# A change to a kernel

A Trainium2 kernel in raw Bass. Each change is traced through the code before it is run; then its result is given, and at the end why.

## The reference

~~~python
import numpy as np
import jax
import jax.numpy as jnp
def _softmax(x, axis=-1):
    return jax.nn.softmax(x, axis=axis)
def _gelu(x):
    return jax.nn.gelu(x, approximate=True)
def _silu(x):
    return jax.nn.silu(x)
def _sigmoid(x):
    return jax.nn.sigmoid(x)
def _layernorm(x, axis=-1, eps=1e-05):
    m = jnp.mean(x, axis=axis, keepdims=True)
    v = jnp.var(x, axis=axis, keepdims=True)
    return (x - m) / jnp.sqrt(v + eps)
def _scatter_add(tgt, idx, src, axis=0):
    return tgt.at[idx].add(src)
def _segment_sum(src, seg, n):
    return jax.ops.segment_sum(src, seg, n)
kernel_name = 'mk_macaron_d1_jaxref_r8_966a44'
def setup_inputs(seed: int=0):
    np.random.seed(seed)
    _w = jnp.asarray
    def _L0_attn_setup():
        import jax, jax.numpy as jnp
        import numpy as np
        HIDDEN = 256
        KEY_DIM = 256
        NUM_HEADS = 16
        EPS = 1e-05
        def rms_norm(x, w, eps=EPS):
            ms = jnp.mean(x * x, axis=-1, keepdims=True)
            return x * jax.lax.rsqrt(ms + eps) * w
        key = jax.random.key(seed)
        ks = jax.random.split(key, 6)
        bound = 1.0 / np.sqrt(HIDDEN)
        x = jax.random.normal(ks[0], (2, 256, HIDDEN), dtype=jnp.float32)
        rms_w = jnp.ones((HIDDEN,), dtype=jnp.float32)
        Wq = jax.random.uniform(ks[1], (HIDDEN, KEY_DIM), jnp.float32, -bound, bound)
        Wk = jax.random.uniform(ks[2], (HIDDEN, KEY_DIM), jnp.float32, -bound, bound)
        Wv = jax.random.uniform(ks[3], (HIDDEN, KEY_DIM), jnp.float32, -bound, bound)
        Wo = jax.random.uniform(ks[4], (KEY_DIM, HIDDEN), jnp.float32, -bound, bound)
        return {'x': x, 'rms_w': rms_w, 'Wq': Wq, 'Wk': Wk, 'Wv': Wv, 'Wo': Wo}
    _L0_attn_in = _L0_attn_setup()
    def _L0_ffn_setup():
        import jax, jax.numpy as jnp
        import numpy as np
        B, S, D, FF, E = (4, 256, 256, 1024, 2)
        key = jax.random.key(seed)
        k0, k1, k2, k3, k4 = jax.random.split(key, 5)
        s = 0.02
        return {'hidden_states': jax.random.normal(k0, (B, S, D), jnp.float32), 'gate_w': jax.random.normal(k1, (E, D), jnp.float32) * s, 'w_gate': jax.random.normal(k2, (E, FF, D), jnp.float32) * s, 'w_up': jax.random.normal(k3, (E, FF, D), jnp.float32) * s, 'w_down': jax.random.normal(k4, (E, D, FF), jnp.float32) * s}
    _L0_ffn_in = _L0_ffn_setup()
    _d = {'L0_attn_x': _L0_attn_in['x'], 'L0_attn_rms_w': _L0_attn_in['rms_w'], 'L0_attn_Wq': _L0_attn_in['Wq'], 'L0_attn_Wk': _L0_attn_in['Wk'], 'L0_attn_Wv': _L0_attn_in['Wv'], 'L0_attn_Wo': _L0_attn_in['Wo'], 'L0_ffn_gate_w': _L0_ffn_in['gate_w'], 'L0_ffn_w_gate': _L0_ffn_in['w_gate'], 'L0_ffn_w_up': _L0_ffn_in['w_up'], 'L0_ffn_w_down': _L0_ffn_in['w_down']}
    _x0 = _d['L0_attn_x']
    _d['L0_attn_x'] = jax.random.normal(jax.random.fold_in(jax.random.key(seed), 1), (8, 512, 256), dtype=_x0.dtype)
    del _x0
    return _d
def reference(L0_attn_x, L0_attn_rms_w, L0_attn_Wq, L0_attn_Wk, L0_attn_Wv, L0_attn_Wo, L0_ffn_gate_w, L0_ffn_w_gate, L0_ffn_w_up, L0_ffn_w_down):
    def _L0_attn_ref(x, rms_w, Wq, Wk, Wv, Wo):
        import jax, jax.numpy as jnp
        import numpy as np
        HIDDEN = 256
        KEY_DIM = 256
        NUM_HEADS = 16
        EPS = 1e-05
        def rms_norm(x, w, eps=EPS):
            ms = jnp.mean(x * x, axis=-1, keepdims=True)
            return x * jax.lax.rsqrt(ms + eps) * w
        B, S, _ = x.shape
        residual = x
        xn = rms_norm(x, rms_w)
        q = (xn @ Wq).reshape(B, S, NUM_HEADS, KEY_DIM // NUM_HEADS)
        k = (xn @ Wk).reshape(B, S, NUM_HEADS, KEY_DIM // NUM_HEADS)
        v = (xn @ Wv).reshape(B, S, NUM_HEADS, KEY_DIM // NUM_HEADS)
        scale = 1.0 / jnp.sqrt(jnp.float32(KEY_DIM))
        scores = jnp.einsum('bshd,bthd->bhst', q, k) * scale
        causal = jnp.tril(jnp.ones((S, S), dtype=bool))
        scores = jnp.where(causal[None, None], scores, -jnp.inf)
        probs = jax.nn.softmax(scores, axis=-1)
        out = jnp.einsum('bhst,bthd->bshd', probs, v).reshape(B, S, KEY_DIM)
        return out @ Wo + residual
    def _L0_ffn_ref(hidden_states, gate_w, w_gate, w_up, w_down):
        import jax, jax.numpy as jnp
        import numpy as np
        B, S, D, FF, E = (4, 256, 256, 1024, 2)
        b, s, d = hidden_states.shape
        x = hidden_states.reshape(-1, d)
        logits = x @ gate_w.T
        probs = jax.nn.softmax(logits.astype(jnp.float32), axis=-1)
        sel = jnp.argmax(probs, axis=-1)
        top_w = jnp.take_along_axis(probs, sel[:, None], axis=-1)
        onehot = jax.nn.one_hot(sel, gate_w.shape[0], dtype=x.dtype)
        g = jnp.einsum('td,efd->etf', x, w_gate)
        u = jnp.einsum('td,efd->etf', x, w_up)
        h = jax.nn.silu(g) * u
        y = jnp.einsum('etf,edf->etd', h, w_down)
        out = jnp.einsum('etd,te->td', y, onehot * top_w)
        return out.reshape(b, s, d)
    x = L0_attn_x
    x = x + 0.5 * _L0_ffn_ref(_layernorm(x, axis=-1), L0_ffn_gate_w, L0_ffn_w_gate, L0_ffn_w_up, L0_ffn_w_down)
    x = x + _L0_attn_ref(_layernorm(x, axis=-1), L0_attn_rms_w, L0_attn_Wq, L0_attn_Wk, L0_attn_Wv, L0_attn_Wo)
    x = x + 0.5 * _L0_ffn_ref(_layernorm(x, axis=-1), L0_ffn_gate_w, L0_ffn_w_gate, L0_ffn_w_up, L0_ffn_w_down)
    return x
_drawn_inputs = setup_inputs
def setup_inputs(seed=0):
    import zlib
    import numpy as np
    out = dict(_drawn_inputs(seed))
    spreads = {'L0_attn_rms_w': (1.0, 0.6)}
    factors = {'L0_attn_Wq': 8.0,
     'L0_attn_Wk': 8.0,
     'L0_attn_Wv': 2.836,
     'L0_attn_Wo': 2.777,
     'L0_ffn_gate_w': 5.196,
     'L0_ffn_w_gate': 3.817,
     'L0_ffn_w_up': 3.774,
     'L0_ffn_w_down': 3.773}
    for name, (base, spread) in spreads.items():
        noise = np.random.default_rng([zlib.crc32(name.encode()), seed]).standard_normal(out[name].shape)
        drawn = base * np.exp(spread * noise) if base else spread * noise
        out[name] = jnp.asarray(drawn.astype(out[name].dtype))
    for name, factor in factors.items():
        out[name] = (out[name] * factor).astype(out[name].dtype)
    return out
~~~

## The kernel

This version passes the check below. Parts that the changes do not touch are left out, as marked.

~~~python
from contextlib import ExitStack
import concourse.bass as bass
from concourse import mybir
F32 = mybir.dt.float32
F32R = mybir.dt.float32r
BF16 = mybir.dt.bfloat16
F16 = mybir.dt.float16
I32 = mybir.dt.int32
ALU = mybir.AluOpType
ACT = mybir.ActivationFunctionType
AX = mybir.AxisListType
P = 128
B, S, D = 8, 512, 256
E, FF = 2, 1024
H = 16
HD = D // H
T = S // P
KB = D // P
FB = FF // P
EPS = 1e-5
HUGE = 3e38
QPART = [0, 1, 0, 1]
KPART = [0, 0, 1, 1]
ROWS = HD * len(QPART)
MAX_ROWS = 3
MAX_AT_ROW = ROWS + 1
VW = 2 * HD + 1
HALVES = 2
HH = H // HALVES
GROUPS = 4
HG = H // GROUPS
PAIRS = HG // 2
ATTN_EXP = 5
MAX_SCALE = 2.0**15
TWO_SCALES = 2.0**113 * (1 + 0x7800 / 2**23)
WQ, WK, WV, WO = 0, D, 2 * D, 3 * D
QF = FB // 2
WE = 2 * 2 * KB * FF
DE = 2 * FB * D
XSCALE = 2.0**11
H_SCALE = 2.0**-54
PASSES = [[("first", 0)], [("first", 1)], [("first", 2), ("first", 3)], [("first", 4), ("first", 5)], [("second", 0)],
          [("second", 1)], [("first", 6)], [("first", 7), ("second", 2)], [("second", 3), ("second", 4)],
          [("second", 5)], [("second", 6)], [("second", 7)]]
ITEMS = [(n, i, what, b) for n, batches in enumerate(PASSES) for i, (what, b) in enumerate(batches)]
ITEM_OF = {(what, b): k for k, (n, i, what, b) in enumerate(ITEMS)}
SLOTS = [T * len(batches) + 1 for batches in PASSES]
ITEM_AT, SLOT_AT = [0], [0]
# ... lines 49 to 51 left out
UNITS = [(n, s, q) for n, slots in enumerate(SLOTS) for s in range(slots) for q in range(2)]
MAX_SLOTS = max(SLOTS)
PLACES = MAX_SLOTS * P
MAX_COUNT = 2**10
XBUFS = 6
ROUTES = 4
ONES_UNIT = 8
SPARE = [u for u, (n, s, q) in enumerate(UNITS) if q == 1 and n in (0, 1, len(PASSES) - 1)]
LAST_EARLY = max(u for u in SPARE if UNITS[u][0] < 2)
FIRST_LATE = min(u for u in SPARE if UNITS[u][0] >= 2)
S_FILLS = [[(0, 3, 0)], [(1, 3, 0)], [(0, 0, 0), (0, 2, 128)], [(1, 0, 0), (1, 2, 128)], [(0, 1, 0), (1, 1, 256)]]
ST_FILLS = [[(0, 0, 0)], [(1, 0, 0)], [(0, 1, 0), (0, 3, 384)], [(1, 1, 0), (1, 3, 384)], [(0, 2, 0), (1, 2, 256)]]
KINDS = len(S_FILLS)
FILLS = KINDS * PAIRS
PARTS = B * GROUPS
PROJ = [("q", 0), ("k", 0), ("v", 0), ("v", 1), ("q", 1), ("k", 1)]
NP = len(PROJ)
GU_PIECES, DOWN_PIECES = 8, 4
PIECES = GU_PIECES + DOWN_PIECES + KB
UNIT_POINTS = 6
SLOT_POINTS = 2 * UNIT_POINTS
PASS_AT = [SLOT_POINTS * at for at in SLOT_AT[:4]] + [336, 396, 462, 522, 630, 738, 798, 865]
PART_AT = 115
PART_POINTS = 21
FILL_POINTS = PART_POINTS / 10
LEAD = 33
PAIR_LAG = 9
NORM_AT = [-40, -39.5, -38.5, -36, -34, -32.4]
RESIDUAL_AT = -33
PROJ_AT = [-30.7, -28.2, -25.7, -23.2, -20.7, -18.2]
STORE_LAG = 1.0
QK_IN_AT = [-22, -16, -14, -14]
MAX_PARTS_AT = 21.5
ROW_MAX_AT = 24
SOFTMAX_AT = 31
PV_LAG = 3
ROW_MIN_LAG = 0.0
HID_LAG = 0.0
TANH_LAG = 0.0
EXP_LAG = 0.0
GATHER_LAG = 8
UPDATE_LAG = 16
OUT_AT = [122, 123.5, 125.5, 127.5]
ROUTE_STEPS = [("l_stats", 0, 0.0), ("l_stats", 1, 0.5), ("l_rstd", 0, 1.5), ("l_norm", 0, 4.0),
               ("l_split", 0, 6.0), ("l_dlogit", 0, 6.5), ("l_exp", 0, 10.5), ("l_prefix", 0, 11.0),
               ("l_pos", 0, 11.2), ("l_coef", 0, 13.0), ("l_scatter", 0, 14.5), ("l_load", 0, 19.0)]
START_AT = {("l_stats", 0): -60, ("l_stats", 1): -59.9, ("l_rstd", 0): -59.8, ("l_norm", 0): -59.7,
            ("l_split", 0): -59.6, ("l_dlogit", 0): -56.5, ("l_exp", 0): -56.4, ("l_prefix", 0): -55.9,
            ("l_pos", 0): -55.8, ("l_coef", 0): 20, ("l_scatter", 0): -55, ("l_load", 0): -54}
MAX_AT = [-59, -58, -57, -56, -55, -54, -53, -52, -51.2, -51, -46.8, -46.6]
SCALE_AT = [-50.5, 3.9, 23]
SPLIT_AT = [-50, -49, -48, -47, -46, 1.2, 2.2, 4, 5, 7, 13, 15, 26, 28]
def part_at(p, point):
    return PART_AT + PART_POINTS * p + point
def master():
    plan = []
    def put(at, *stage):
        plan.append((at, len(plan), stage))
    for u, (n, s, q) in enumerate(UNITS):
        p = PASS_AT[n] + SLOT_POINTS * s + UNIT_POINTS * q
        if s == 0 and q == 1:
            put(p, "flags", n)
        for kb in range(KB):
            put(p + kb, "gate", u, kb)
            put(p + 2 + kb, "up", u, kb)
            put(p + 10 + kb, "down", u, kb)
# ... lines 118 to 123 left out
    for k, (n, i, what, b) in enumerate(ITEMS):
        end = PASS_AT[n] + SLOT_POINTS * SLOTS[n] + 5.2 * i
        put(end + GATHER_LAG, "y_gather", k)
        at = end + UPDATE_LAG
        if what == "first":
            at = min(at, part_at(GROUPS * b, NORM_AT[0]) - 1)
        put(at, "x_update", k)
        at = PASS_AT[n] - LEAD - PAIR_LAG * (len(PASSES[n]) - 1 - i)
        if what == "second":
            at = max(at, part_at(GROUPS * b, OUT_AT[3] + 1))
        elif b >= 2:
            put(at - 8, "x_load", b)
        for stage, part, off in ROUTE_STEPS:
# ... lines 137 to 141 left out
    for w, at in enumerate(MAX_AT):
        put(at, "w_max", w)
    for k, at in enumerate(SCALE_AT):
# ... lines 145 to 149 left out
        first = GROUPS * b
# ... lines 151 to 177 left out
    def __init__(self, eng, sem):
        self.eng, self.sem, self.n = eng, sem, 0
    def __call__(self, ins):
        self.n += 1
        ins.then_inc(self.sem, 1)
        self.eng.wait_ge(self.sem, self.n)
def macaron(nc, x, rms_w, gate_w, w_gate, w_up, w_down, w_attn, out):
    with ExitStack() as ctx:
        def sb(name, shape, dt):
            return ctx.enter_context(nc.sbuf_tensor(name, shape, dt))
        def bank(name):
            return ctx.enter_context(nc.psum_tensor(name, [P, S], F32))
        def sem(name):
            return ctx.enter_context(nc.semaphore(name))
        def sems(name, n):
            return [sem(f"{name}{i}") for i in range(n)]
        w16 = sb("w16", [P, E * WE], F16)
# ... lines 195 to 197 left out
        x_buf = [sb(f"x_buf{n}", [P, T, D], F32) for n in range(XBUFS)]
        o_buf = sb("o_buf", [P, T, D], F32)
        xn_f = sb("xn_f", [P, T, D], F32)
        xs = sb("xs", [P, T, 2, D], F16)
        x_t = [sb(f"x_t{n}", [P, 2 * KB * PLACES], F16) for n in range(2)]
        ys = [sb(f"ys{n}", [P, D], F32) for n in range(2)]
        yt = [sb(f"yt{n}", [P, T, D], F32) for n in range(2)]
        xt_hi = sb("xt_hi", [P, KB, S], F32R)
        xt_lo = sb("xt_lo", [P, KB, S], F32R)
        hid = sb("hid", [P, 2, S], F32)
# ... lines 208 to 234 left out
        tmp_pool = sb("tmp_pool", [P, 2, T], F32)
        row_min = sb("row_min", [P, 2, HG, T, T], F32)
        max_parts = sb("max_parts", [P, MAX_ROWS, HG * T], F16)
        max_rest = sb("max_rest", [P, HG, T], F32)
        max_rows = sb("max_rows", [MAX_ROWS * HG * T, P], F16)
        o_sum = sb("o_sum", [P, 2, T, HD], F32)
        recip = sb("recip", [P, 2, T], F32)
# ... lines 242 to 249 left out
        e_abs = sb("e_abs", [P, T], F32)
        prob = sb("prob", [P, T], F32)
        sel0 = [sb(f"sel0{n}", [P, T + 1], BF16) for n in range(2)]
        from_top = [sb(f"from_top{n}", [P, T], F32) for n in range(2)]
        from_top_i = sb("from_top_i", [P, T], I32)
        high_place = sb("high_place", [P, T], F32)
        place = [sb(f"place{n}", [P, T], I32) for n in range(ROUTES)]
        coef = [sb(f"coef{n}", [P, T], F32) for n in range(ROUTES)]
        low_count = [sb(f"low_count{n}", [1, 1], I32) for n in range(3)]
        w_max = sb("w_max", [P, GU_PIECES + DOWN_PIECES], F32)
        w_max1 = sb("w_max1", [P, 3], F32)
# ... lines 261 to 265 left out
        w_two16 = sb("w_two16", [1, 2], BF16)
        w_scale = sb("w_scale", [P, 3, 2], F32)
        g_scale = sb("g_scale", [P, 1], F32)
        y_scale = sb("y_scale", [P, 1], F32)
        s_scale = sb("s_scale", [P, 1], F32)
        ps_g, ps_u, ps_y = bank("ps_g"), bank("ps_u"), bank("ps_y")
        ps_w = [bank(f"ps_w{n}") for n in range(3)]
        ps_v = [bank(f"ps_v{n}") for n in range(2)]
        ps_o = [v[:, 0:2 * T * VW].rearrange("p (h i c) -> p h i c", h=2, i=T) for v in ps_v]
        qk_scratch = nc.dram_tensor("qk_scratch", [2 * HALVES, 2, HH, HD, S], F16, kind="Internal").ap()
        max_scratch = nc.dram_tensor("max_scratch", [GROUPS, MAX_ROWS * HG * T, P], F16, kind="Internal").ap()
        x_sorted = [nc.dram_tensor(f"x_sorted{n}", [PLACES, 2 * D], F16, kind="Internal").ap() for n in range(2)]
        y_sorted = [nc.dram_tensor(f"y_sorted{n}", [PLACES, D], F32, kind="Internal").ap() for n in range(2)]
        w_in = sems("w_in", PIECES)
        small_in, x_in, x_out = sem("small_in"), sems("x_in", B), sems("x_out", B)
        max_saved, max_in = sem("max_saved"), sem("max_in")
        qk_saved, qk_loaded = sems("qk_saved", HALVES), sems("qk_loaded", GROUPS)
        zeroed, scattered, xt_loaded = sems("zeroed", 2), sem("scattered"), sem("xt_loaded")
        y_saved, gathered = sems("y_saved", 2), sems("gathered", 2)
        const_ready, ones_ready, diff_ready = sem("const_ready"), sem("ones_ready"), sem("diff_ready")
        zero_ready, v_ones_ready = sem("zero_ready"), sem("v_ones_ready")
# ... lines 287 to 291 left out
        l_dlogit, l_exp, l_prefix, l_pos = sem("l_dlogit"), sem("l_exp"), sem("l_prefix"), sem("l_pos")
# ... lines 293 to 295 left out
        g_done, u_done, tanh_done = sem("g_done"), sem("u_done"), sem("tanh_done")
        gated, h_done = sem("gated"), sem("h_done")
        h_hi_done, h_lo_done = sem("h_hi_done"), sem("h_lo_done")
        down_done, y_copied, x_updated = sem("down_done"), sem("y_copied"), sem("x_updated")
        proj_done, part1_done, part2_done = sem("proj_done"), sem("part1_done"), sem("part2_done")
        min_done = sem("min_done")
        s_done, max_done, max_parts_done, mt_done, max_rows_done = (
# ... lines 303 to 307 left out
        dve_link, pool_link = sem("dve_link"), sem("pool_link")
        def flat(ap):
            return ap.rearrange("p a b -> p (a b)")
        def w_at(kind, part, kb, f):
            return ((kind * 2 + part) * KB + kb) * FF + f
        def wd_at(part, f):
            return (part * FB + f) * D
# ... lines 315 to 336 left out
        def x_of(b):
            return x_buf[b % XBUFS]
        sets = {st[1:3]: n for n, st in enumerate([st for st in order if st[0] == "transpose" and st[3] == 0])}
        bank_of, free, turns = {}, {}, [None, None, None]
        for st in order:
# ... lines 342 to 352 left out
        def lo_of(f):
            if f % KINDS == KINDS - 1:
                return lo_pool_done, f // KINDS + 1
            return lo_done, f - f // KINDS + 1
        def y_stores(n, parity):
            return 16 * ((SLOT_AT[n + 1] + 1 - parity) // 2)
        def gate_bank(u):
            return ps_v[0] if u in SPARE else ps_g
        def up_bank(u):
            return ps_v[1] if u in SPARE else ps_u
        def bank_user(u):
            same = [v for v in range(max(u - 2, 0), u) if (v in SPARE) == (u in SPARE)]
            return same[-1] if same else None
        def x_t_of(n):
            return x_t[n % 2][:, 0:2 * KB * P * SLOTS[n]].rearrange("p (c t) -> p c t", c=2 * KB)
        block = ctx.enter_context(nc.Block())
        @block.sync
        def _(sp):
            def batch_view(ap, b):
                return ap[b].rearrange("(i p) d -> p i d", p=P)
            sp.dma_start(x_of(0)[:], batch_view(x, 0)).then_inc(x_in[0], 16)
            sp.dma_start(o_buf[:, 0:E, :], gate_w.partition_broadcast(P)).then_inc(small_in, 16)
            sp.dma_start(rms_col[:], rms_w).then_inc(small_in, 16)
            def zero(n, blocks):
                for i in blocks:
                    sp.dma_start(x_sorted[n][i * P:(i + 1) * P, :], yt[0][:, 0, :].bitcast(F16)).then_inc(zeroed[n], 16)
            for w in range(PIECES):
                sp.dma_start(stage[w], raw[w]).then_inc(w_in[w], 16)
                if w == GU_PIECES // 2 - 1:
                    sp.wait_ge(zero_ready, 1)
                    zero(0, range(SLOTS[0]))
                elif w == GU_PIECES + DOWN_PIECES - 1:
                    sp.dma_start(x_of(1)[:], batch_view(x, 1)).then_inc(x_in[1], 16)
            for st in order:
                what = st[0]
                if what == "x_load":
                    b = st[1]
                    if b >= XBUFS:
                        sp.wait_ge(x_out[b - XBUFS], 16)
                    elif b >= 3:
                        sp.wait_ge(w_ready, PIECES)
                    sp.dma_start(x_of(b)[:], batch_view(x, b)).then_inc(x_in[b], 16)
                elif what == "l_load":
                    n = st[1]
                    sp.wait_ge(scattered, 64 * ITEM_AT[n + 1])
                    if n >= 2:
                        sp.wait_ge(u_done, 2 * SLOT_AT[n - 1])
                    sp.dma_start_transpose(x_t_of(n), x_sorted[n % 2][0:P * SLOTS[n], :]).then_inc(xt_loaded, 16)
                    if n == 0:
                        zero(1, range(MAX_SLOTS))
                        zero(0, range(SLOTS[0], MAX_SLOTS))
                elif what == "x_update" and ITEMS[st[1]][2] == "second":
                    k = st[1]
                    b = ITEMS[k][3]
                    sp.wait_ge(x_updated, k + 1)
                    sp.dma_start(batch_view(out, b), x_of(b)[:]).then_inc(x_out[b], 16)
                elif what == "qk_store" and PROJ[st[2]][0] != "v":
                    b, m = st[1:]
                    kind, g = PROJ[m]
                    c = "qk".index(kind)
                    sp.wait_ge(part2_done, NP * b + m + 1)
                    sp.dma_start(qk_scratch[2 * g + c].rearrange("r h d t -> (h d) r t"),
                                 qk_parts[:, c]).then_inc(qk_saved[g], 16)
                elif what == "qk_in":
                    p = st[1]
                    b, r = p // GROUPS, p % GROUPS
                    g = r * HALVES // GROUPS
                    sp.wait_ge(qk_saved[g], 32 * (b + 1))
                    if b == 0:
                        sp.wait_ge(ones_ready, 1)
                    else:
                        sp.wait_ge(st_done, FILLS * (p - GROUPS + 1))
                    to = slice(HG * r, HG * r + HG)
                    of = slice(HG * r - HH * g, HG * r - HH * g + HG)
# ... lines 427 to 432 left out
                elif what == "row_max":
                    p = st[1]
                    g = p % GROUPS
                    heads = slice(HG * g, HG * g + HG)
                    sp.wait_ge(max_rows_done, p + 1)
                    sp.dma_start(max_scratch[g], max_rows[:]).then_inc(max_saved, 16)
                    sp.wait_ge(max_saved, 16 * (p + 1))
                    sp.dma_start(qt[MAX_AT_ROW:MAX_AT_ROW + MAX_ROWS, heads].rearrange("r h t -> r (h t)"),
                                 max_scratch[g].rearrange("(r n) s -> r (n s)", r=MAX_ROWS)).then_inc(max_in, 16)
            for b in range(B):
                sp.wait_ge(x_out[b], 16)
        @block.gpsimd
        def _(pool):
            link = Links(pool, pool_link)
            pool.memset(yt[0][:, 0, :], 0.0).then_inc(zero_ready, 1)
            link(pool.memset(ident[:], 0.0))
            link(pool.affine_select(out=ident[:], in_=ident[:], compare_op=ALU.not_equal, fill=1.0,
                                    base=0, pattern=[[-1, P]], channel_multiplier=1))
# ... lines 451 to 467 left out
            for st in order:
# ... lines 469 to 476 left out
                    link(pool.tensor_scalar(l_minus_mean[:], mean, -1.0, None, ALU.mult))
                    link(pool.tensor_tensor(l_scale[:], l_tmp[:], minus_half[:], ALU.pow))
                    pool.tensor_tensor(l_shift[:], l_scale[:], l_minus_mean[:], ALU.mult).then_inc(l_rstd, 1)
                elif what == "l_split":
                    n = st[1]
                    pool.wait_ge(l_hi, n + 1)
                    pool.tensor_tensor(xs[:, :, 1, :], xn_f[:], xs[:, :, 0, :], ALU.subtract).then_inc(l_lo, 1)
                elif what == "l_scatter":
                    n = st[1]
                    pool.wait_ge(l_pos, n + 1)
                    pool.wait_ge(l_lo, n + 1)
                    p = ITEMS[n][0]
                    if p == 0:
                        pool.wait_ge(zeroed[0], 16 * SLOTS[0])
                    elif p < 3:
                        pool.wait_ge(zeroed[p % 2], 16 * MAX_SLOTS)
                    if p >= 2:
                        pool.wait_ge(xt_loaded, 16 * (p - 1))
                    for i in range(T):
                        pool.indirect_dma_start(
                            x_sorted[p % 2], bass.IndirectOffsetOnAxis(ap=place[n % ROUTES][:, i:i + 1], axis=0),
                            xs[:, i].rearrange("p a d -> p (a d)"), None).then_inc(scattered, 16)
                elif what == "y_gather":
                    n = st[1]
                    p = ITEMS[n][0]
                    for parity in range(2):
                        pool.wait_ge(y_saved[parity], y_stores(p, parity))
                    if n >= 2:
                        pool.wait_ge(x_updated, n - 1)
                    elif n == 0:
                        for parity in range(2):
                            pool.wait_ge(zeroed[parity], 16 * MAX_SLOTS)
                    for i in range(T):
                        pool.indirect_dma_start(
                            yt[n % 2][:, i, :], None, y_sorted[p % 2][0:P * SLOTS[p], :],
                            bass.IndirectOffsetOnAxis(ap=place[n % ROUTES][:, i:i + 1], axis=0)
                        ).then_inc(gathered[n % 2], 16)
                elif what == "rstd":
                    b = st[1]
# ... lines 516 to 524 left out
                    pool.tensor_scalar(res_scale[:], scales[:, 0], 1.0, None,
                                       ALU.add).then_inc(res_scale_done, 1)
                elif what == "ones":
                    pool.wait_ge(w_ready, GU_PIECES)
# ... lines 529 to 544 left out
        def _(act):
            for st in order:
# ... lines 547 to 587 left out
                elif what == "tanh":
# ... lines 589 to 593 left out
                    if u >= 2:
                        act.wait_ge(h_lo_done, 2 * u - 2)
                    act.activation(hid[:, u % 2, :], gate_bank(u)[:], ACT.Tanh, scale=g_scale[:]).then_inc(tanh_done, 1)
                elif what == "h_split":
                    u = st[1]
                    act.wait_ge(h_done, u + 1)
                    if u >= 2:
                        act.wait_ge(down_done, u - 1)
                    act.activation(h_hi[:, u % 2], hid[:, u % 2, :], ACT.Copy).then_inc(h_hi_done, 1)
                elif what == "y_out":
                    g = st[1]
                    act.wait_ge(down_done, 2 * g + 2)
                    if g >= 2:
                        act.wait_ge(y_saved[g % 2], 16 * (g // 2))
                    act.activation(ys[g % 2][:], ps_y[:, 0:D], ACT.Copy).then_inc(y_copied, 1)
                elif what == "y_store":
                    g = st[1]
                    n, s, _ = UNITS[2 * g]
                    act.wait_ge(y_copied, g + 1)
                    if s == 0 and n >= 2:
                        for parity in range(min(ITEM_AT[n - 1], 2)):
                            act.wait_ge(gathered[parity], 64 * ((ITEM_AT[n - 1] + 1 - parity) // 2))
                    act.dma_start(y_sorted[n % 2][s * P:(s + 1) * P, :], ys[g % 2][:]).then_inc(y_saved[g % 2], 16)
                elif what == "norm":
                    b = st[1]
# ... lines 619 to 673 left out
        def _(dve):
# ... lines 675 to 678 left out
            for st in order:
# ... lines 680 to 687 left out
                elif what == "w_scale":
# ... lines 689 to 713 left out
                    ins = dve.tensor_copy(w_scale[:, k], ps[:, 0:2])
                    if k == 0:
                        link(ins)
                        dve.tensor_scalar(y_scale[:], w_scale[:, 0, 0:1], w_scale[:, 0, 0:1], H_SCALE * 2.0**24,
                                          ALU.mult, ALU.mult)
                        ins = dve.tensor_scalar(g_scale[:], w_scale[:, 0, 1:2], 0.5 / XSCALE, None, ALU.mult)
                        ins.then_inc(w_scale_done, 1)
                    else:
                        ins.then_inc(w_scale_done, 1)
                        dve.wait_ge(w_scale_done, k + 1)
                        if k == 1:
                            link(dve.tensor_scalar(y_scale[:], y_scale[:], w_scale[:, 1, 0:1], None, ALU.mult))
                        else:
                            dve.tensor_scalar(s_scale[:], w_scale[:, 2, 1:2], w_scale[:, 2, 1:2], -1.0 / 16.0,
                                              ALU.mult, ALU.mult).then_inc(s_scale_done, 1)
# ... lines 729 to 759 left out
                elif what == "l_dlogit":
# ... lines 761 to 774 left out
                    dve.scalar_tensor_tensor(out=neg_abs[:], in0=dlogit[:], scalar=-1.0, in1=dlogit[:],
                                             op0=ALU.mult, op1=ALU.min).then_inc(l_dlogit, 1)
                elif what == "l_pos":
                    n = st[1]
                    ps = bank_of["l_prefix", n, 0]
                    r = n % ROUTES
                    dve.wait_ge(l_dlogit, n + 1)
                    dve.wait_ge(l_prefix, n + 1)
                    if n >= ROUTES:
                        dve.wait_ge(gathered[n % 2], 64 * ((n - ROUTES) // 2 + 1))
                    p, i = ITEMS[n][0:2]
                    ins = dve.tensor_tensor(place[r][:], high_place[:], ps[:, 0:T], ALU.add)
                    if i == len(PASSES[p]) - 1:
                        ins = dve.tensor_copy(low_count[p % 3][:], ps[0:1, T:T + 1])
                    ins.then_inc(l_pos, 1)
                elif what == "l_coef":
                    n = st[1]
                    r = n % ROUTES
                    dve.wait_ge(l_exp, n + 1)
                    link(dve.tensor_scalar(prob[:], e_abs[:], 1.0, y_scale[:], ALU.add, ALU.mult))
                    link(dve.reciprocal(coef[r][:], prob[:]))
                elif what == "x_update":
                    n = st[1]
                    b = ITEMS[n][3]
                    dve.wait_ge(gathered[n % 2], 64 * (n // 2 + 1))
                    for i in range(T):
                        ins = dve.scalar_tensor_tensor(out=x_of(b)[:, i, :], in0=yt[n % 2][:, i, :],
                                                       scalar=coef[n % ROUTES][:, i:i + 1], in1=x_of(b)[:, i, :],
                                                       op0=ALU.mult, op1=ALU.add)
                    ins.then_inc(x_updated, 1)
                elif what == "hid":
                    u = st[1]
                    h = hid[:, u % 2, :]
# ... lines 808 to 814 left out
                elif what == "stats":
                    b, part = st[1:]
                    if part == 0:
                        dve.wait_ge(x_updated, ITEM_OF["first", b] + 1)
                    for i in halves[part]:
                        ins = dve.bn_stats(bn6[:, i, :], x_of(b)[:, i, :])
                    if part:
# ... lines 822 to 858 left out
                elif what == "row_min":
# ... lines 860 to 873 left out
                    if f == FILLS - 1:
                        dve.wait_ge(max_done, FILLS * p + f)
                        dve.tensor_reduce(row_min[:, p % 2, :, 0, 2], row_min[:, p % 2, :, 1:, 0], AX.X,
                                          ALU.min).then_inc(min_done, 1)
                elif what == "max_parts":
                    p = st[1]
                    dve.wait_ge(max_done, FILLS * (p + 1))
                    dve.wait_ge(min_done, p + 1)
                    if p:
                        dve.wait_ge(mt_done, p)
                    minima = row_min[:, p % 2, :, 0, :]
                    part = [max_parts[:, r].rearrange("p (h i) -> p h i", i=T) for r in range(3)]
                    link(dve.tensor_scalar(part[0], minima, -1.0 / MAX_SCALE, None, ALU.mult))
                    link(dve.scalar_tensor_tensor(out=max_rest[:], in0=minima, scalar=-1.0 / MAX_SCALE, in1=part[0],
                                                  op0=ALU.mult, op1=ALU.subtract))
                    link(dve.tensor_copy(part[1], max_rest[:]))
                    dve.tensor_tensor(part[2], max_rest[:], part[1],
                                      ALU.subtract).then_inc(max_parts_done, 1)
                elif what == "p_lo" and st[2] % KINDS < KINDS - 1:
                    f = FILLS * st[1] + st[2]
                    dve.wait_ge(exp_done, f + 1)
                    dve.tensor_tensor(p_lo[:, f % 4], p_f32[:, f % 3], p_hi[:, f % 4],
                                      ALU.subtract).then_inc(lo_done, 1)
                elif what == "o_norm":
                    p, r = st[1:]
# ... lines 899 to 919 left out
            def three(out_ap, a, b, first, last, check=True):
                n = len(a)
                for i in range(n):
                    (a_hi, a_lo), (b_hi, b_lo) = a[i], b[i]
                    for j, (l, r) in enumerate(((a_hi, b_hi), (a_hi, b_lo), (a_lo, b_hi))):
                        ins = pe.matmul(out_ap, l, r, start=first and i == 0 and j == 0,
                                        stop=last and i == n - 1 and j == 2, skip_group_check=not check)
                return ins
            count, expert = {}, {}
            def gate_up(u, kind, part, kb, f):
                n, s, _ = UNITS[u]
                at = w_at(kind, part, kb, f * P)
                if s in (0, SLOTS[n] - 1):
                    at += WE * (s > 0)
                    return w16[:, at:at + P]
                return w16[:, bass.ds(expert[n, s] + at, P)]
            def down(u, part, f):
                n, s, _ = UNITS[u]
                at = wd_at(part, f)
                if s in (0, SLOTS[n] - 1):
                    at += DE * (s > 0)
                    return wd16[:, at:at + D]
                return wd16[:, bass.ds(expert[n, s] // 2 + at, D)]
# ... lines 943 to 1110 left out
def kernel(L0_attn_x, L0_attn_rms_w, L0_attn_Wq, L0_attn_Wk, L0_attn_Wv, L0_attn_Wo, L0_ffn_gate_w,
# ... lines 1112 to 1115 left out
    def rows(w):
        w = np.asarray(w)
        w = w.reshape(*w.shape[:-2], w.shape[-2] // P, P, w.shape[-1])
        return np.ascontiguousarray(np.moveaxis(w, -2, 0))
# ... lines 1120 to 1130 left out
    args = [nc.dram_tensor(n, a.shape, mybir.dt.from_np(a.dtype), kind="ExternalInput").ap()
            for n, a in arrays.items()]
    args.append(nc.dram_tensor("out", (B, S, D), F32, kind="ExternalOutput").ap())
# ... lines 1134 to 1137 left out
~~~

## The check

Each version is built for the chip and then run in the instruction-level simulator with its race detector on. The run must end, and the outputs must be finite and agree with the reference within bounds. A version can fail by a data race, a semaphore race, a deadlock, NaN or inf, wrong values, a read of memory that it has not written, or a refusal by the build. The simulator fills memory that was never written with NaN and refuses most reads of bytes that still belong to an earlier tile.

## Change 1, to the kernel above

~~~diff
--- before.py
+++ after.py
@@ -22,7 +22,7 @@
 QPART = [0, 1, 0, 1]
 KPART = [0, 0, 1, 1]
 ROWS = HD * len(QPART)
-MAX_ROWS = 3
+MAX_ROWS = 2
 MAX_AT_ROW = ROWS + 1
 VW = 2 * HD + 1
 HALVES = 2
@@ -38,6 +38,7 @@
 WE = 2 * 2 * KB * FF
 DE = 2 * FB * D
 XSCALE = 2.0**11
+XW = D + 16
 H_SCALE = 2.0**-54
 PASSES = [[("first", 0)], [("first", 1)], [("first", 2), ("first", 3)], [("first", 4), ("first", 5)], [("second", 0)],
           [("second", 1)], [("first", 6)], [("first", 7), ("second", 2)], [("second", 3), ("second", 4)],
@@ -89,15 +90,16 @@
 HID_LAG = 0.0
 TANH_LAG = 0.0
 EXP_LAG = 0.0
+COEF_LAG = 1.0
 GATHER_LAG = 8
 UPDATE_LAG = 16
 OUT_AT = [122, 123.5, 125.5, 127.5]
 ROUTE_STEPS = [("l_stats", 0, 0.0), ("l_stats", 1, 0.5), ("l_rstd", 0, 1.5), ("l_norm", 0, 4.0),
-               ("l_split", 0, 6.0), ("l_dlogit", 0, 6.5), ("l_exp", 0, 10.5), ("l_prefix", 0, 11.0),
+               ("l_split", 0, 6.0), ("l_dlogit", 0, 6.0), ("l_low", 0, 8.5), ("l_exp", 0, 10.5), ("l_prefix", 0, 11.0),
                ("l_pos", 0, 11.2), ("l_coef", 0, 13.0), ("l_scatter", 0, 14.5), ("l_load", 0, 19.0)]
 START_AT = {("l_stats", 0): -60, ("l_stats", 1): -59.9, ("l_rstd", 0): -59.8, ("l_norm", 0): -59.7,
-            ("l_split", 0): -59.6, ("l_dlogit", 0): -56.5, ("l_exp", 0): -56.4, ("l_prefix", 0): -55.9,
-            ("l_pos", 0): -55.8, ("l_coef", 0): 20, ("l_scatter", 0): -55, ("l_load", 0): -54}
+            ("l_split", 0): -59.6, ("l_dlogit", 0): -57.5, ("l_low", 0): -56.5, ("l_exp", 0): -56.4, ("l_prefix", 0): -55.9,
+            ("l_pos", 0): -55.8, ("l_coef", 0): -55.7, ("l_scatter", 0): -55, ("l_load", 0): -54}
 MAX_AT = [-59, -58, -57, -56, -55, -54, -53, -52, -51.2, -51, -46.8, -46.6]
 SCALE_AT = [-50.5, 3.9, 23]
 SPLIT_AT = [-50, -49, -48, -47, -46, 1.2, 2.2, 4, 5, 7, 13, 15, 26, 28]
@@ -111,6 +113,7 @@
         p = PASS_AT[n] + SLOT_POINTS * s + UNIT_POINTS * q
         if s == 0 and q == 1:
             put(p, "flags", n)
+            put(p + COEF_LAG, "coef", n)
         for kb in range(KB):
             put(p + kb, "gate", u, kb)
             put(p + 2 + kb, "up", u, kb)
@@ -124,10 +127,7 @@
     for k, (n, i, what, b) in enumerate(ITEMS):
         end = PASS_AT[n] + SLOT_POINTS * SLOTS[n] + 5.2 * i
         put(end + GATHER_LAG, "y_gather", k)
-        at = end + UPDATE_LAG
-        if what == "first":
-            at = min(at, part_at(GROUPS * b, NORM_AT[0]) - 1)
-        put(at, "x_update", k)
+        put(end + UPDATE_LAG, "x_update", k)
         at = PASS_AT[n] - LEAD - PAIR_LAG * (len(PASSES[n]) - 1 - i)
         if what == "second":
             at = max(at, part_at(GROUPS * b, OUT_AT[3] + 1))
@@ -198,10 +198,12 @@
         x_buf = [sb(f"x_buf{n}", [P, T, D], F32) for n in range(XBUFS)]
         o_buf = sb("o_buf", [P, T, D], F32)
         xn_f = sb("xn_f", [P, T, D], F32)
-        xs = sb("xs", [P, T, 2, D], F16)
+        xs_rows = sb("xs_rows", [P, T, XW], F32)
+        xs = xs_rows[:, :, 0:D].bitcast(F16).rearrange("p i (a d) -> p i a d", a=2)
+        xs_coef = xs_rows[:, :, D:D + 1]
         x_t = [sb(f"x_t{n}", [P, 2 * KB * PLACES], F16) for n in range(2)]
         ys = [sb(f"ys{n}", [P, D], F32) for n in range(2)]
-        yt = [sb(f"yt{n}", [P, T, D], F32) for n in range(2)]
+        zeros = sb("zeros", [P, XW], F32)
         xt_hi = sb("xt_hi", [P, KB, S], F32R)
         xt_lo = sb("xt_lo", [P, KB, S], F32R)
         hid = sb("hid", [P, 2, S], F32)
@@ -235,7 +237,6 @@
         tmp_pool = sb("tmp_pool", [P, 2, T], F32)
         row_min = sb("row_min", [P, 2, HG, T, T], F32)
         max_parts = sb("max_parts", [P, MAX_ROWS, HG * T], F16)
-        max_rest = sb("max_rest", [P, HG, T], F32)
         max_rows = sb("max_rows", [MAX_ROWS * HG * T, P], F16)
         o_sum = sb("o_sum", [P, 2, T, HD], F32)
         recip = sb("recip", [P, 2, T], F32)
@@ -254,7 +255,8 @@
         from_top_i = sb("from_top_i", [P, T], I32)
         high_place = sb("high_place", [P, T], F32)
         place = [sb(f"place{n}", [P, T], I32) for n in range(ROUTES)]
-        coef = [sb(f"coef{n}", [P, T], F32) for n in range(ROUTES)]
+        coef_in = [sb(f"coef_in{n}", [P, MAX_SLOTS], F32) for n in range(2)]
+        coef = [sb(f"coef{n}", [P, MAX_SLOTS], F32) for n in range(2)]
         low_count = [sb(f"low_count{n}", [1, 1], I32) for n in range(3)]
         w_max = sb("w_max", [P, GU_PIECES + DOWN_PIECES], F32)
         w_max1 = sb("w_max1", [P, 3], F32)
@@ -266,7 +268,7 @@
         w_two16 = sb("w_two16", [1, 2], BF16)
         w_scale = sb("w_scale", [P, 3, 2], F32)
         g_scale = sb("g_scale", [P, 1], F32)
-        y_scale = sb("y_scale", [P, 1], F32)
+        y_inv = sb("y_inv", [P, 1], F32)
         s_scale = sb("s_scale", [P, 1], F32)
         ps_g, ps_u, ps_y = bank("ps_g"), bank("ps_u"), bank("ps_y")
         ps_w = [bank(f"ps_w{n}") for n in range(3)]
@@ -274,7 +276,7 @@
         ps_o = [v[:, 0:2 * T * VW].rearrange("p (h i c) -> p h i c", h=2, i=T) for v in ps_v]
         qk_scratch = nc.dram_tensor("qk_scratch", [2 * HALVES, 2, HH, HD, S], F16, kind="Internal").ap()
         max_scratch = nc.dram_tensor("max_scratch", [GROUPS, MAX_ROWS * HG * T, P], F16, kind="Internal").ap()
-        x_sorted = [nc.dram_tensor(f"x_sorted{n}", [PLACES, 2 * D], F16, kind="Internal").ap() for n in range(2)]
+        x_sorted = [nc.dram_tensor(f"x_sorted{n}", [PLACES, XW], F32, kind="Internal").ap() for n in range(2)]
         y_sorted = [nc.dram_tensor(f"y_sorted{n}", [PLACES, D], F32, kind="Internal").ap() for n in range(2)]
         w_in = sems("w_in", PIECES)
         small_in, x_in, x_out = sem("small_in"), sems("x_in", B), sems("x_out", B)
@@ -296,7 +298,8 @@
         g_done, u_done, tanh_done = sem("g_done"), sem("u_done"), sem("tanh_done")
         gated, h_done = sem("gated"), sem("h_done")
         h_hi_done, h_lo_done = sem("h_hi_done"), sem("h_lo_done")
-        down_done, y_copied, x_updated = sem("down_done"), sem("y_copied"), sem("x_updated")
+        down_done, y_copied = sem("down_done"), sem("y_copied")
+        l_coef, coef_loaded, coef_done, y_inv_done = sem("l_coef"), sems("coef_loaded", 2), sem("coef_done"), sem("y_inv_done")
         proj_done, part1_done, part2_done = sem("proj_done"), sem("part1_done"), sem("part2_done")
         min_done = sem("min_done")
         s_done, max_done, max_parts_done, mt_done, max_rows_done = (
@@ -375,7 +378,7 @@
             sp.dma_start(rms_col[:], rms_w).then_inc(small_in, 16)
             def zero(n, blocks):
                 for i in blocks:
-                    sp.dma_start(x_sorted[n][i * P:(i + 1) * P, :], yt[0][:, 0, :].bitcast(F16)).then_inc(zeroed[n], 16)
+                    sp.dma_start(x_sorted[n][i * P:(i + 1) * P, :], zeros[:]).then_inc(zeroed[n], 16)
             for w in range(PIECES):
                 sp.dma_start(stage[w], raw[w]).then_inc(w_in[w], 16)
                 if w == GU_PIECES // 2 - 1:
@@ -397,14 +400,19 @@
                     sp.wait_ge(scattered, 64 * ITEM_AT[n + 1])
                     if n >= 2:
                         sp.wait_ge(u_done, 2 * SLOT_AT[n - 1])
-                    sp.dma_start_transpose(x_t_of(n), x_sorted[n % 2][0:P * SLOTS[n], :]).then_inc(xt_loaded, 16)
+                    sp.dma_start_transpose(x_t_of(n), x_sorted[n % 2][0:P * SLOTS[n], 0:D].bitcast(F16)).then_inc(xt_loaded, 16)
+                    if n >= 2:
+                        sp.wait_ge(coef_done, n - 1)
+                    sp.dma_start(coef_in[n % 2][:, 0:SLOTS[n]].unsqueeze(2), x_sorted[n % 2][
+                        0:P * SLOTS[n], D:D + 1].rearrange("(s p) c -> p s c", p=P),
+                        allow_slow_non_contiguous=True).then_inc(coef_loaded[n % 2], 16)
                     if n == 0:
                         zero(1, range(MAX_SLOTS))
                         zero(0, range(SLOTS[0], MAX_SLOTS))
                 elif what == "x_update" and ITEMS[st[1]][2] == "second":
                     k = st[1]
                     b = ITEMS[k][3]
-                    sp.wait_ge(x_updated, k + 1)
+                    sp.wait_ge(gathered[k % 2], 64 * (k // 2 + 1))
                     sp.dma_start(batch_view(out, b), x_of(b)[:]).then_inc(x_out[b], 16)
                 elif what == "qk_store" and PROJ[st[2]][0] != "v":
                     b, m = st[1:]
@@ -444,7 +452,8 @@
         @block.gpsimd
         def _(pool):
             link = Links(pool, pool_link)
-            pool.memset(yt[0][:, 0, :], 0.0).then_inc(zero_ready, 1)
+            pool.memset(zeros[:], 0.0).then_inc(zero_ready, 1)
+            pool.memset(xs_rows[:, :, D:], 0.0)
             link(pool.memset(ident[:], 0.0))
             link(pool.affine_select(out=ident[:], in_=ident[:], compare_op=ALU.not_equal, fill=1.0,
                                     base=0, pattern=[[-1, P]], channel_multiplier=1))
@@ -477,7 +486,7 @@
                     link(pool.tensor_scalar(l_minus_mean[:], mean, -1.0, None, ALU.mult))
                     link(pool.tensor_tensor(l_scale[:], l_tmp[:], minus_half[:], ALU.pow))
                     pool.tensor_tensor(l_shift[:], l_scale[:], l_minus_mean[:], ALU.mult).then_inc(l_rstd, 1)
-                elif what == "l_split":
+                elif what == "l_low":
                     n = st[1]
                     pool.wait_ge(l_hi, n + 1)
                     pool.tensor_tensor(xs[:, :, 1, :], xn_f[:], xs[:, :, 0, :], ALU.subtract).then_inc(l_lo, 1)
@@ -485,6 +494,7 @@
                     n = st[1]
                     pool.wait_ge(l_pos, n + 1)
                     pool.wait_ge(l_lo, n + 1)
+                    pool.wait_ge(l_coef, n + 1)
                     p = ITEMS[n][0]
                     if p == 0:
                         pool.wait_ge(zeroed[0], 16 * SLOTS[0])
@@ -495,21 +505,28 @@
                     for i in range(T):
                         pool.indirect_dma_start(
                             x_sorted[p % 2], bass.IndirectOffsetOnAxis(ap=place[n % ROUTES][:, i:i + 1], axis=0),
-                            xs[:, i].rearrange("p a d -> p (a d)"), None).then_inc(scattered, 16)
+                            xs_rows[:, i, :], None).then_inc(scattered, 16)
+                elif what == "coef":
+                    n = st[1]
+                    pool.wait_ge(coef_loaded[n % 2], 16 * (n // 2 + 1))
+                    if n == 0:
+                        pool.wait_ge(y_inv_done, 1)
+                    elif n >= 2:
+                        pool.wait_ge(y_copied, SLOT_AT[n - 1])
+                    pool.tensor_scalar(coef[n % 2][:, 0:SLOTS[n]], coef_in[n % 2][:, 0:SLOTS[n]], y_inv[:], None,
+                                       ALU.mult).then_inc(coef_done, 1)
                 elif what == "y_gather":
                     n = st[1]
                     p = ITEMS[n][0]
                     for parity in range(2):
                         pool.wait_ge(y_saved[parity], y_stores(p, parity))
                     if n >= 2:
-                        pool.wait_ge(x_updated, n - 1)
-                    elif n == 0:
-                        for parity in range(2):
-                            pool.wait_ge(zeroed[parity], 16 * MAX_SLOTS)
+                        pool.wait_ge(gathered[n % 2], 64 * (n // 2))
+                    b = ITEMS[n][3]
                     for i in range(T):
                         pool.indirect_dma_start(
-                            yt[n % 2][:, i, :], None, y_sorted[p % 2][0:P * SLOTS[p], :],
-                            bass.IndirectOffsetOnAxis(ap=place[n % ROUTES][:, i:i + 1], axis=0)
+                            x_of(b)[:, i, :], None, y_sorted[p % 2][0:P * SLOTS[p], :],
+                            bass.IndirectOffsetOnAxis(ap=place[n % ROUTES][:, i:i + 1], axis=0), compute_op=ALU.add
                         ).then_inc(gathered[n % 2], 16)
                 elif what == "rstd":
                     b = st[1]
@@ -605,7 +622,9 @@
                     act.wait_ge(down_done, 2 * g + 2)
                     if g >= 2:
                         act.wait_ge(y_saved[g % 2], 16 * (g // 2))
-                    act.activation(ys[g % 2][:], ps_y[:, 0:D], ACT.Copy).then_inc(y_copied, 1)
+                    n, s, _ = UNITS[2 * g]
+                    act.wait_ge(coef_done, n + 1)
+                    act.activation(ys[g % 2][:], ps_y[:, 0:D], ACT.Copy, scale=coef[n % 2][:, s:s + 1]).then_inc(y_copied, 1)
                 elif what == "y_store":
                     g = st[1]
                     n, s, _ = UNITS[2 * g]
@@ -714,7 +733,7 @@
                     ins = dve.tensor_copy(w_scale[:, k], ps[:, 0:2])
                     if k == 0:
                         link(ins)
-                        dve.tensor_scalar(y_scale[:], w_scale[:, 0, 0:1], w_scale[:, 0, 0:1], H_SCALE * 2.0**24,
+                        dve.tensor_scalar(y_inv[:], w_scale[:, 0, 1:2], w_scale[:, 0, 1:2], 1.0 / (H_SCALE * 2.0**24),
                                           ALU.mult, ALU.mult)
                         ins = dve.tensor_scalar(g_scale[:], w_scale[:, 0, 1:2], 0.5 / XSCALE, None, ALU.mult)
                         ins.then_inc(w_scale_done, 1)
@@ -722,7 +741,7 @@
                         ins.then_inc(w_scale_done, 1)
                         dve.wait_ge(w_scale_done, k + 1)
                         if k == 1:
-                            link(dve.tensor_scalar(y_scale[:], y_scale[:], w_scale[:, 1, 0:1], None, ALU.mult))
+                            dve.tensor_scalar(y_inv[:], y_inv[:], w_scale[:, 1, 1:2], None, ALU.mult).then_inc(y_inv_done, 1)
                         else:
                             dve.tensor_scalar(s_scale[:], w_scale[:, 2, 1:2], w_scale[:, 2, 1:2], -1.0 / 16.0,
                                               ALU.mult, ALU.mult).then_inc(s_scale_done, 1)
@@ -789,19 +808,11 @@
                     ins.then_inc(l_pos, 1)
                 elif what == "l_coef":
                     n = st[1]
-                    r = n % ROUTES
                     dve.wait_ge(l_exp, n + 1)
-                    link(dve.tensor_scalar(prob[:], e_abs[:], 1.0, y_scale[:], ALU.add, ALU.mult))
-                    link(dve.reciprocal(coef[r][:], prob[:]))
-                elif what == "x_update":
-                    n = st[1]
-                    b = ITEMS[n][3]
-                    dve.wait_ge(gathered[n % 2], 64 * (n // 2 + 1))
-                    for i in range(T):
-                        ins = dve.scalar_tensor_tensor(out=x_of(b)[:, i, :], in0=yt[n % 2][:, i, :],
-                                                       scalar=coef[n % ROUTES][:, i:i + 1], in1=x_of(b)[:, i, :],
-                                                       op0=ALU.mult, op1=ALU.add)
-                    ins.then_inc(x_updated, 1)
+                    if n:
+                        dve.wait_ge(scattered, 64 * n)
+                    link(dve.tensor_scalar(prob[:], e_abs[:], 1.0, None, ALU.add))
+                    dve.reciprocal(xs_coef, prob[:].unsqueeze(2)).then_inc(l_coef, 1)
                 elif what == "hid":
                     u = st[1]
                     h = hid[:, u % 2, :]
@@ -815,7 +826,8 @@
                 elif what == "stats":
                     b, part = st[1:]
                     if part == 0:
-                        dve.wait_ge(x_updated, ITEM_OF["first", b] + 1)
+                        k = ITEM_OF["first", b]
+                        dve.wait_ge(gathered[k % 2], 64 * (k // 2 + 1))
                     for i in halves[part]:
                         ins = dve.bn_stats(bn6[:, i, :], x_of(b)[:, i, :])
                     if part:
@@ -882,13 +894,10 @@
                     if p:
                         dve.wait_ge(mt_done, p)
                     minima = row_min[:, p % 2, :, 0, :]
-                    part = [max_parts[:, r].rearrange("p (h i) -> p h i", i=T) for r in range(3)]
+                    part = [max_parts[:, r].rearrange("p (h i) -> p h i", i=T) for r in range(MAX_ROWS)]
                     link(dve.tensor_scalar(part[0], minima, -1.0 / MAX_SCALE, None, ALU.mult))
-                    link(dve.scalar_tensor_tensor(out=max_rest[:], in0=minima, scalar=-1.0 / MAX_SCALE, in1=part[0],
-                                                  op0=ALU.mult, op1=ALU.subtract))
-                    link(dve.tensor_copy(part[1], max_rest[:]))
-                    dve.tensor_tensor(part[2], max_rest[:], part[1],
-                                      ALU.subtract).then_inc(max_parts_done, 1)
+                    dve.scalar_tensor_tensor(out=part[1], in0=minima, scalar=-1.0 / MAX_SCALE, in1=part[0],
+                                             op0=ALU.mult, op1=ALU.subtract).then_inc(max_parts_done, 1)
                 elif what == "p_lo" and st[2] % KINDS < KINDS - 1:
                     f = FILLS * st[1] + st[2]
                     dve.wait_ge(exp_done, f + 1)
~~~

### Trace

1. Hunks in order.
- `MAX_ROWS` 3 to 2: shapes of `max_parts`, `max_rows`, `max_scratch`, the `qt` rows.
- `XW = 272`: row width in fp32 words.
- `COEF_LAG`, `l_low` stage, `l_dlogit` and `l_coef` times; new `coef` stage; `x_update` clamp removed.
- `xs_rows` [128,4,272] with views `xs`, `xs_coef`; `yt` replaced by `zeros`; `max_rest` removed; `coef_in`, `coef` [128,9] twice; `y_scale` becomes `y_inv`; `x_sorted` F32 [1152,272].
- Semaphores: `x_updated` removed; `l_coef`, `coef_loaded[2]`, `coef_done`, `y_inv_done` added.
- SP: zeroing from `zeros`; sliced transpose; coef load; output store waits on `gathered`.
- Pool: two memsets; `l_split` renamed `l_low`; scatter of whole rows; `coef` stage; gather adds into `x_of(b)`.
- ACT: `y_out` scaled by `coef`.
- DVE: `y_inv`; `l_coef` writes `xs_coef`; `x_update` removed; `stats` waits on `gathered`; two max parts.

2. Constants. SLOTS = 5,5,9,9,5,5,5,9,9,5,5,5; SLOT_AT = 0,5,10,19,28,…; ITEM_AT = 0,1,2,4,6,… (lines partly left out; these follow from use). SBUF per partition, the small removals aside: minus 8192 (`yt`), plus 1088, plus 256, plus 144. The total shrinks.

3. `pool.memset(xs_rows[:, :, D:], 0.0)` has no increment. Is it ordered before the DVE write of `xs_coef`, column 256? The next instruction is `link(pool.memset(ident[:], 0.0))`, and Pool waits on it. DVE `l_coef` waits `l_exp`, downstream of Pool's `l_rstd`, issued after that link. All of this rests on the linked memset's completion covering the earlier one. The Trainium skill, "GPSIMD Engine Reference", has each core serving its own 16 partitions instruction after instruction, with completion needing all eight cores. Both memsets span 128 partitions, which supports the order. Columns 257 to 271 get zeros before the first scatter reads them.

4. `xs_coef` reuse. Item n writes after `dve.wait_ge(scattered, 64 * n)`; the scatter reads after `pool.wait_ge(l_coef, n + 1)`. Can `scattered` reach 64n by mixed increments? Item n's four DMAs are issued only after `l_coef` reaches n+1, which follows that wait. For n=1: 64, n=15: 960, each met only by earlier items. SP's `64 * ITEM_AT[n + 1]` is unchanged. Closed by the `l_coef` wait.

5. `gathered[parity]` counts. `pool.wait_ge(gathered[n % 2], 64 * (n // 2))`: n=2 waits 64 (item 0), n=15 waits 448 (items 1..13). Only one item per parity is in flight, so 64·(k//2+1) means item k landed. SP store k=6: 256 on parity 0 = items 0,2,4,6. `stats` for b=0: 64. Both right.

6. Accumulating gather into `x_of(b)`. For a "first" item the earlier readers of x are the route's stats and norm. The gather waits `y_saved`, which follows the down matmuls, `xt_loaded`, the scatter, and `l_lo`/`l_pos`, so those reads come first. The four DMAs write distinct `i`. Accumulate is on GpSimd, the permitted queue. Later readers on ACT and DVE (`norm`, residual) are left out; they follow `stats` only if their printed chain continues, not decidable here.

7. Values. Before: y/((1+e)·y_scale) with y_scale = s0²·H·2^24·s1. After: y·(1/(1+e))·y_inv, with column 1 of `w_scale` acting as the inverse (as `g_scale` uses it). 1/(2^-54·2^24) = 2^30, finite. Unused sorted rows carry coefficient 0 or a stale finite one and are never gathered. The first `y_inv` write has no increment; the k=1 read-modify-write follows `dve.wait_ge(w_scale_done, 2)`, incremented by a later DVE instruction. Two fp16 max parts leave a row shift common to all keys of a row, which the normalisation divides out.

8. `coef` and `coef_in`. SP overwrites `coef_in[n%2]` after `coef_done >= n-1` (pass n-2 read). Pool overwrites `coef[n%2]` after `y_copied >= SLOT_AT[n-1]`: n=2 gives 5, all slots of pass 0. ACT reads after `coef_done >= n+1`. Placement: `coef` 0 is at PASS_AT+6+1 = 7, `y_inv` at 3.9, the load at -54; `y_out` needs `down_done >= 2`, with down of unit 1 at 16. No cycle appears. Closed.

9. The new SP read of `x_sorted[n % 2]`, column 256. Writers before it: the zero DMAs and the scatter, covered by `scattered`. Who writes it afterwards? First, `zero(0, range(SLOTS[0], MAX_SLOTS))` touches rows 640 up, while the read covers rows 0..639: disjoint. Second, the scatter of pass p = n+2 rewrites all 272 words of rows in the same tensor.

10. What orders that scatter after the coef load of pass p-2? Its wait is `pool.wait_ge(xt_loaded, 16 * (p - 1))`, which only the transposes increment. For p=2 that is 16: pass 0's transpose alone. The coef DMA was issued after that transpose and signals `coef_loaded`, so this wait does not cover it. Pool order might: `coef` stage p-2 waits `coef_loaded`. For p=2, item 2: at = 120-33-9 = 78, scatter at 92.5; `coef` 0 at 7 is earlier on Pool. p=3: at = 228-42 = 186, `coef` 1 at 67. p=8: at ≥ 630-42 = 588, `coef` 6 at 469. p=11: at ≥ 832, `coef` 9 at 745. In each case Pool has already passed `pool.wait_ge(coef_loaded[n % 2], ...)` before issuing the scatter, which closes the suspicion.

11. Removed waits. The n==0 `zeroed` waits protected `yt[0]`, now unwritten under that role; `zeros` is never rewritten. The scatter keeps its own `zeroed` waits. `l_pos` still waits on `gathered` before reusing `place`. The removed clamp affects only SP's "second" stores, since "first" `x_update` now has no handler.

12. Does DVE `stats` wait on a gather placed later on Pool behind something that needs `stats`? b=0: gather at 0+60+8 = 68, `stats` at 115-40 = 75. b=1: 128 against 159. b=2: 120+108+8 = 236 against 243. b=3: 241.2 against 327. b=4: 344 against 411. b=6: 462+60+8 = 530 against 579. b=7: 522+108+8 = 638 against 663. Every gather precedes its `stats` and Pool's `rstd`.

13. `l_low` moves to 8.5, after `l_dlogit` at 6.0. It reads `xn_f` after `l_hi`; the next norm's wait on `l_lo` is left out. For paired items spaced 9 apart, item n+1's `l_norm` at 13 follows `l_low` at 8.5, and its `l_split` at 15 follows the scatter at 14.5. `l_coef` n+1 at 22 waits on that scatter. At start, `l_coef` -55.7 lies after `l_exp` -56.4 and before the scatter at -55. Other engines' `l_split` handlers are left out.

14. Legality. The transpose source is now 512 F16 of each 544-element row, 2-byte, issued from SP; the Trainium skill, "DMA: Bandwidth & Descriptors", lists no contiguity demand for it. The coef DMA has at most 1152 one-word descriptors. The ACT scale is an SBUF [128,1] fp32 pointer; Pool's `tensor_scalar` stays in SBUF. Whether the builder accepts the strided transpose or the indirect add is not visible.

15. Weighing. No certain fault was found. The riskiest new accesses are the coef load against the later scatter, closed by Pool's `coef_loaded` wait; the accumulating gather, closed by `y_saved` and the `gathered` waits; and the unlinked memset against `xs_coef`, resting on the following `link`. A race report on that memset or a build refusal remains possible. The forecast is a pass.

Verdict before the run: it passes the check (chance of passing: 66 in 100).

### Result

The version passed the check. It also gave the right result on a Trainium2 chip.

## Why change 1 passed

A near version produced NaN or inf:

~~~text
NonfiniteError: xs_rows has 5 nan elements, 0.007180606617647059%
~~~

From that version to this one (the hunks that bear on the fault; one other is left out):

~~~diff
--- before.py
+++ after.py
@@ -39,5 +39,5 @@
 DE = 2 * FB * D
 XSCALE = 2.0**11
-XW = 2 * D + 32
+XW = D + 16
 H_SCALE = 2.0**-54
 PASSES = [[("first", 0)], [("first", 1)], [("first", 2), ("first", 3)], [("first", 4), ("first", 5)], [("second", 0)],
@@ -199,10 +199,10 @@
         o_buf = sb("o_buf", [P, T, D], F32)
         xn_f = sb("xn_f", [P, T, D], F32)
-        xs_rows = sb("xs_rows", [P, T, XW], F16)
-        xs = xs_rows[:, :, 0:2 * D].rearrange("p i (a d) -> p i a d", a=2)
-        xs_coef = xs_rows[:, :, 2 * D:2 * D + 2].bitcast(F32)
+        xs_rows = sb("xs_rows", [P, T, XW], F32)
+        xs = xs_rows[:, :, 0:D].bitcast(F16).rearrange("p i (a d) -> p i a d", a=2)
+        xs_coef = xs_rows[:, :, D:D + 1]
         x_t = [sb(f"x_t{n}", [P, 2 * KB * PLACES], F16) for n in range(2)]
         ys = [sb(f"ys{n}", [P, D], F32) for n in range(2)]
-        zeros = sb("zeros", [P, XW], F16)
+        zeros = sb("zeros", [P, XW], F32)
         xt_hi = sb("xt_hi", [P, KB, S], F32R)
         xt_lo = sb("xt_lo", [P, KB, S], F32R)
@@ -277,5 +277,5 @@
         qk_scratch = nc.dram_tensor("qk_scratch", [2 * HALVES, 2, HH, HD, S], F16, kind="Internal").ap()
         max_scratch = nc.dram_tensor("max_scratch", [GROUPS, MAX_ROWS * HG * T, P], F16, kind="Internal").ap()
-        x_sorted = [nc.dram_tensor(f"x_sorted{n}", [PLACES, XW], F16, kind="Internal").ap() for n in range(2)]
+        x_sorted = [nc.dram_tensor(f"x_sorted{n}", [PLACES, XW], F32, kind="Internal").ap() for n in range(2)]
         y_sorted = [nc.dram_tensor(f"y_sorted{n}", [PLACES, D], F32, kind="Internal").ap() for n in range(2)]
         w_in = sems("w_in", PIECES)
@@ -401,9 +401,9 @@
                     if n >= 2:
                         sp.wait_ge(u_done, 2 * SLOT_AT[n - 1])
-                    sp.dma_start_transpose(x_t_of(n), x_sorted[n % 2][0:P * SLOTS[n], 0:2 * D]).then_inc(xt_loaded, 16)
+                    sp.dma_start_transpose(x_t_of(n), x_sorted[n % 2][0:P * SLOTS[n], 0:D].bitcast(F16)).then_inc(xt_loaded, 16)
                     if n >= 2:
                         sp.wait_ge(coef_done, n - 1)
                     sp.dma_start(coef_in[n % 2][:, 0:SLOTS[n]].unsqueeze(2), x_sorted[n % 2][
-                        0:P * SLOTS[n], 2 * D:2 * D + 2].bitcast(F32).rearrange("(s p) c -> p s c", p=P),
+                        0:P * SLOTS[n], D:D + 1].rearrange("(s p) c -> p s c", p=P),
                         allow_slow_non_contiguous=True).then_inc(coef_loaded[n % 2], 16)
                     if n == 0:
~~~

The weakest place is the scattered row, which mixes 512 fp16 values with one fp32 coefficient. The check reads a DMA's source in the dtype of the view through which it is read and stops on NaN patterns.

The near version declared `xs_rows` F16 with `XW = 2 * D + 32` and wrote `xs_coef` through `.bitcast(F32)`. Five elements at 0.00718% give 69632 = 128 × 544, the size of one `xs_rows[:, i, :]`, so the reader was likely the scatter. The low half of a coefficient is mantissa bits. As fp16, 2046 of 65536 patterns are NaN, about 4 in 128 if the bits are evenly spread; 5 were reported.

`sb("xs_rows", [P, T, XW], F32)` keeps the same 1088 bytes per row but reads them as fp32, and `x_sorted` matches. An fp32 word is non-finite only when its eight exponent bits are all ones, which needs the upper fp16 to be inf or NaN. Finite fp16 pairs therefore always read as finite. The fp16 view for the transpose, `0:D].bitcast(F16)`, stops before the coefficient.

An fp16 DMA copy between equal dtypes moves bytes unchanged, so the near version would likely be harmless on a chip; not run.

The trace in hindsight. The forecast was right. Steps 4, 5, 8 and 10 decided it by closing the ordering risks, and their counts hold on recount. No step asked whether the mixed row reads as finite in the dtype of the view that the scatter reads, which is where the near version failed.

Step 11 is false in "affects only SP's "second" stores": the clamp sat under `if what == "first"`, so it never moved a "second" store.

Steps 2, 6, 12 and 13 rested on left-out lines, and step 7 inferred that column 1 of `w_scale` is the inverse. The result settles step 15's doubts: the builder accepted the strided transpose and the indirect add, and the unlinked memset drew no race report.

To carry over. When a change packs values of two dtypes into one row that a DMA moves whole, check that every byte reads as finite in the dtype of the view through which the DMA reads it. Finite fp16 pairs are safe as fp32, while halves of an fp32 value read as fp16 can be NaN.
